# A change to a kernel

A Trainium2 kernel in raw Bass. Each change is traced through the code before it is run; then its result is given, and at the end why.

## The inputs

From the reference program:

~~~python
kernel_name = 'mk_decoder_postln_d2_seqx_r8_44b737'
~~~

The reference program's inputs, by name, type and shape:

~~~text
x: float32 [32, 64, 256]
ctx_1024: float32 [32, 64, 128]
mask_BxS2_bf1: bool [32, 64]
L0_attn_Wq: float32 [256, 256]
L0_attn_Wk: float32 [16, 256]
L0_attn_Wv: float32 [16, 256]
L0_attn_Wo: float32 [256, 256]
L0_xattn_Wq: float32 [256, 2048]
L0_xattn_Wk: float32 [128, 2048]
L0_xattn_Wv: float32 [128, 2048]
L0_xattn_Wo: float32 [2048, 256]
L0_xattn_gq: float32 [128]
L0_xattn_gk: float32 [128]
L0_ffn_w_gate: int8 [256, 1024]
L0_ffn_w_up: int8 [256, 1024]
L0_ffn_w_down: int8 [1024, 256]
L0_ffn_s_gate: float32 [1024]
L0_ffn_s_up: float32 [1024]
L0_ffn_s_down: float32 [256]
L1_attn_Wq_c: float32 [256, 64]
L1_attn_Wq_up: float32 [64, 2048]
L1_attn_Wk: float32 [256, 128]
L1_attn_Wv: float32 [256, 128]
L1_attn_W_comp: float32 [4096, 128]
L1_attn_q_norm_w: float32 [128]
L1_attn_k_norm_w: float32 [128]
L1_attn_sink: float32 [16]
L1_attn_Wg: float32 [4, 512, 256]
L1_attn_Wo: float32 [1024, 256]
L1_xattn_Wq: float32 [256, 2048]
L1_xattn_Wk: float32 [128, 1024]
L1_xattn_Wv: float32 [128, 1024]
L1_xattn_Wo: float32 [2048, 256]
L1_ffn_wq_gate: int32 [704, 256]
L1_ffn_s_gate: float32 [704]
L1_ffn_wq_up: int32 [704, 256]
L1_ffn_s_up: float32 [704]
L1_ffn_wq_down: int32 [256, 704]
L1_ffn_s_down: float32 [256]
~~~

## The kernel

This version passes the check below. Parts that the changes do not touch are left out, as marked.

~~~python
from contextlib import ExitStack
import concourse.bass as bass
from concourse import mybir
F32 = mybir.dt.float32
BF16 = mybir.dt.bfloat16
I32 = mybir.dt.int32
I8 = mybir.dt.int8
U8 = mybir.dt.uint8
ALU = mybir.AluOpType
ACT = mybir.ActivationFunctionType
AX = mybir.AxisListType
P = 128
B, T, D = 32, 64, 256
NT = B * T // P
NC = 4
CT = NT // NC
CN = CT * P
CB = CN // T
KD = D // P
H = 16
HD = 128
NU = H // 2
NB = 4
W1 = T + NB
# ... lines 25 to 31 left out
        self.eng, self.sem, self.base, self.n, self.it, self.per = eng, sem, 0, 0, None, 0
    def enter(self, it, per):
        self.it, self.per, self.n = it, per, 0
# ... lines 35 to 38 left out
    def then(self, ins):
        ins.then_inc(self.sem, 1)
        if self.it is None:
            self.base += 1
            self.eng.wait_ge(self.sem, self.base)
        else:
            self.n += 1
            self.eng.wait_ge(self.sem, self.it * self.per + (self.base + self.n))
def build(nc, a, out):
    ctx = ExitStack()
    with ctx:
        def sb(name, shape, dt=F32):
            return ctx.enter_context(nc.sbuf_tensor(name, shape, dt))
        def sem(name):
            return ctx.enter_context(nc.semaphore(name))
        X = sb("X", [P, NT, D])
# ... lines 55 to 61 stand in the diff
        WU = sb("WU", [P, 8192])
        E = sb("E", [P, 2, 2, CT, W1])
        PT = sb("PT", [P, 2 * CN])
        OT = sb("OT", [P, 2, 2 * CN])
        Y = sb("Y", [P, CT, D])
        ident = sb("ident", [P, P])
        identb = sb("identb", [P, P], BF16)
# ... lines 69 to 73 left out
        cos1 = sb("cos1", [64, T])
# ... lines 75 to 80 stand in the diff
        rowsB = sb("rowsB", [P, 2, D])
        kwB = sb("kwB", [32, HD])
# ... lines 83 to 90 stand in the diff
        cb = sb("cb", [P, 2, CT, NB + 1])
        bst = sb("bst", [P, CT, 6])
        mv = sb("mv", [P, CT, 2])
        std = sb("std", [P, CT])
        rstd = sb("rstd", [P, CT])
        ckv = sb("ckv", [32, HD])
        ckt = sb("ckt", [32, HD])
        cks = sb("cks", [32, 4])
        eps5, eps6, eps6b = sb("eps5", [P, 1]), sb("eps6", [P, 1]), sb("eps6b", [P, 1])
        ps = ctx.enter_context(nc.psum_tensor("ps", [P, 8, CN], F32))
        gq_c, gk_c, gqk_c = cols[:, 0:1], cols[:, 1:2], cols[:, 2:3]
        qw_c, kw_c, qkw_c = cols[:, 3:4], cols[:, 4:5], cols[:, 5:6]
        sg0, su0 = cols[:, 6:14], cols[:, 14:22]
        sg1, su1 = cols[:, 22:28], cols[:, 28:34]
        def view(region, at, *shape):
            n = 1
            for s in shape:
                n *= s
            v = region[:, at:at + n]
            if len(shape) == 2:
                v = v.rearrange("p (a b) -> p a b", b=shape[1])
            if len(shape) == 3:
                v = v.rearrange("p (a b c) -> p a b c", b=shape[1], c=shape[2])
            return v
        xq_w = view(R1, 0, KD, H * HD)
        xk_w = view(R1, 4096, H * HD)
# ... lines 117 to 125 stand in the diff
        f1g_w = view(R1, 0, KD, FF1N)
# ... lines 127 to 148 left out
        qT = view(WL, 0, H, CN)
        kT = view(WU, 0, H, CN)
        krms, krs = PT[:, 0:CN], PT[:, CN:2 * CN]
        SQ, KSQ = (OT[:, j, :].rearrange("p (s m) -> p s m", s=2) for j in range(2))
        qcT = view(WU, 0, CN)
        keysT = view(WU, 512, CB, W1)
        vals = view(WU, 1056, CB, HD)
        l1t1, l1t2, l1k = (view(WU, 2080 + CN * j, CN) for j in range(3))
        q1T = view(WU, 0, 2, 2 * CN)
        e0 = view(WL, 2816, 2, CN)
        SQr = [l1t1, l1t2]
        silu_b = view(WL, 0, 2, CN)
        hidT = view(WL, 1024, 2, CN)
        d_x, d_const, d_a0, d_x0, d_x0o, d_f0 = (sem(n) for n in ("d_x", "d_const", "d_a0", "d_x0", "d_x0o", "d_f0"))
        d_l1, d_l1o, d_x1o, d_f1, d_ctx, d_ck, d_out = (
            sem(n) for n in ("d_l1", "d_l1o", "d_x1o", "d_f1", "d_ctx", "d_ck", "d_out"))
# ... lines 165 to 171 stand in the diff
            def __init__(s, n):
                s.q_mm, s.q_ready, s.s_done, s.s_free, s.sub, s.tanh, s.exp, s.cexp = (
# ... lines 174 to 189 stand in the diff
        f_down = [sem("f0_down"), sem("f1_down")]
        def bank(i, n=CN):
            return ps[:, i, 0:n]
# ... lines 193 to 197 left out
        def _(sp):
            def load(dst, src, s):
                sp.dma_start(dst, src).then_inc(s, 16)
# ... lines 201 to 218 left out
            for dst, name in ((sg1, "f1_sg"), (su1, "f1_su")):
                load(dst[:, 0:5], a[name], d_const)
# ... lines 221 to 226 stand in the diff
            for j in range(2):
# ... lines 228 to 233 left out
            load(xq_w, a["x0_q"].rearrange("(k p) n -> p k n", p=P), d_x0)
# ... lines 235 to 241 stand in the diff
                load_ctx(c)
# ... lines 243 to 251 stand in the diff
            load(g_wo, a["l1_o"].rearrange("(m p) n -> p m n", p=P), d_l1o)
            with sp.Fori(0, NC) as c:
                sp.wait_ge(l_ckv, c + 1)
# ... lines 255 to 267 left out
            with sp.Fori(1, NC) as c:
                sp.wait_ge(y_done, c + 4 * NC)
                load_ctx(c)
            with sp.Fori(0, NC) as c:
# ... lines 272 to 278 stand in the diff
            def fetch(L, c):
# ... lines 280 to 317 left out
        def _(pe):
# ... lines 319 to 326 left out
            def score(U, u, n, lhs, rhs, w, mask=None):
# ... lines 328 to 336 left out
                last.then_inc(U.s_done, 1)
            def turn(U, u, n, w):
# ... lines 339 to 358 stand in the diff
                    for t in range(CT):
                        last = mm(Yp[:, t, :], OT[:, u % 2, h * CN + t * P:h * CN + (t + 1) * P], wo(2 * u + h),
                                  start=(u == 0 and h == 0 and t % 2 == 0), stop=(u == NU - 1 and h == 1),
                                  skip_group_check=True)
# ... lines 363 to 438 left out
            with pe.Fori(0, NC) as c:
                transposes(1, c)
# ... lines 441 to 453 stand in the diff
                        if h >= 2:
                            pe.wait_ge(x_qcp, c * H + h - 1)
                            pe.wait_ge(x_qsq, c * H + h - 1)
# ... lines 457 to 459 left out
                        if h >= 2:
                            pe.wait_ge(x_krdy, c * H + h - 1)
                        mm(bank(2 + h % 2), xk_w[:, h * HD:(h + 1) * HD], ctxT[:], start=True, stop=True).then_inc(x_kmm, 1)
                    if h >= 1:
# ... lines 464 to 470 stand in the diff
                        score(U1, u, n, lambda h, b: qT[:, 2 * u + h, b * T:(b + 1) * T],
                              lambda h, b: kT[:, 2 * u + h, b * T:(b + 1) * T], T)
                    if 1 <= u <= NU:
                        turn(U1, u - 1, n - 1, T)
# ... lines 475 to 481 stand in the diff
                    nj = len(sizes)
# ... lines 483 to 504 left out
            for h in range(H):
                if h >= 2:
                    pe.wait_ge(fuse_cp, H + h - 1)
                for k in range(KD):
                    last = mm(bank(h % 2, D), g_wgT[:, 2 * (h // 4) + k, (h % 4) * P:(h % 4 + 1) * P],
# ... lines 510 to 526 stand in the diff
                                  start=(m == 0 and k == 0), stop=(m == 15 and k == 1))
                last.then_inc(l_ckmm, 1)
# ... lines 529 to 538 left out
                pe.transpose(ps[:, 3, 0:32], ckv[:], ident[0:32, 0:32]).then_inc(l_ckT, 1)
                pe.wait_ge(l_keys, 2 * c + 2)
                pe.wait_ge(l_v, c + 1)
# ... lines 542 to 563 stand in the diff
                        score(U3, u, n, lambda h, b: qT[:, 2 * u + h, b * T:(b + 1) * T], lambda h, b: keysT[:, b, :], W1)
# ... lines 565 to 578 left out
            with pe.Fori(0, NC) as c:
# ... lines 580 to 589 left out
                for u in range(NU + 2):
# ... lines 591 to 595 left out
                    if 1 <= u <= NU:
                        turn(U4, u - 1, n - 1, T)
# ... lines 598 to 604 stand in the diff
            ffn(1, 5, FF1_SIZES, f1g_w, f1u_w, f1d_w)
        @block.scalar
        def _(act):
            act_ = act.activation
            def xt_copy(L, c):
                act.wait_ge(xt_psum, c + L * NC + 2)
# ... lines 611 to 622 stand in the diff
                for i in range(2):
                    act.wait_ge(a0_mm, c * 3 + i + 1)
                    act_(q0T[:, i, :], bank((2, 0)[i]), ACT.Copy).then_inc(a0_q, 1)
                for u in range(NU + 1):
# ... lines 627 to 630 left out
                    if u >= 1:
                        act.wait_ge(U0.t_done, n)
                        if u >= 2:
# ... lines 634 to 639 stand in the diff
            with act.Fori(0, NC) as c:
                xt_copy(1, c)
                for h in range(H + 1):
                    if h < H:
# ... lines 644 to 647 left out
                        act.wait_ge(x_kmm, c * H + h + 1)
                        if h >= 2:
                            act.wait_ge(x_ksum, c * H + h - 1)
# ... lines 651 to 661 stand in the diff
                        act.wait_ge(U1.sub, n + 1)
# ... lines 663 to 668 stand in the diff
                with act.Fori(0, NC) as c:
# ... lines 670 to 681 left out
            with act.Fori(0, NC) as c:
                xt_copy(3, c)
                act.wait_ge(l_qcmm, c + 1)
                act_(qcT[0:64, :], ps[0:64, 2, :], ACT.Copy).then_inc(l_qc, 1)
                act.wait_ge(l_kmm, c + 1)
                act_(l1k, bank(0), ACT.Square).then_inc(l_ksq, 1)
# ... lines 688 to 704 stand in the diff
                        act.wait_ge(U3.s_free, n + 1)
                        act_(E[:, u % 2, :, :, 0:T], E[:, u % 2, :, :, 0:T], ACT.Tanh, scale=1.0 / 50.0).then_inc(U3.tanh, 1)
                        act.wait_ge(U3.tanh, n + 1)
                        for h in range(2):
                            act_(E[:, u % 2, h, :, 0:T], E[:, u % 2, h, :, 0:T], ACT.Exp, scale=50.0,
                                 bias=sinkneg[:, 2 * u + h:2 * u + h + 1]).then_inc(U3.exp, 1)
                        act.wait_ge(U3.sub, n + 1)
# ... lines 712 to 717 stand in the diff
                act_(x1a_w[:, KD * h:KD * h + KD, :], ps[:, 0, 0:D].rearrange("p (k m) -> p k m", k=KD), ACT.Copy).then_inc(a_own, 1)
                act_(x1vo_w[:, h, :], ps[:, 1, 0:D], ACT.Copy).then_inc(fuse_cp, 1)
            with act.Fori(0, NC) as c:
                xt_copy(4, c)
                def q_copy(u, n):
# ... lines 723 to 725 left out
                    act_(q1T[:, u % 2, :].rearrange("p (h m) -> p h m", h=2), two(0), ACT.Copy).then_inc(U4.q_ready, 1)
                q_copy(0, c * NU)
                for u in range(NU + 1):
                    n = c * NU + u
                    if u < NU:
                        act.wait_ge(U4.s_free, n + 1)
                        act_(E[:, u % 2, :, :, 0:T], E[:, u % 2, :, :, 0:T], ACT.Exp, scale=HD ** -0.5).then_inc(U4.exp, 1)
                    if u >= 1:
# ... lines 734 to 739 stand in the diff
        def _(v):
            order = Order(v, v_own)
            tt, ts_, red = v.tensor_tensor, v.tensor_scalar, v.tensor_reduce
            def layer_norm(L, c, scale_row=None):
# ... lines 744 to 753 left out
                for t in range(CT):
                    v.tensor_copy(sm[:, 0:1], eps5[:])
# ... lines 756 to 778 stand in the diff
            order.then(v.memset(eps6b[:], 1e-6 * HD))
# ... lines 780 to 793 left out
            with v.Fori(0, NC) as c:
# ... lines 795 to 804 left out
                for u in range(NU):
# ... lines 806 to 808 left out
                    b8 = lambda x: x.unsqueeze(2).broadcast_to([P, 8, T])
                    v.wait_ge(U0.s_done, n + 1)
                    order.then(red(mx[:], s, AX.X, ALU.max))
# ... lines 812 to 826 stand in the diff
                layer_norm(0, c)
            order.leave(NC)
            def softmax_front(U, u, n, scale=None):
                s = ps[:, 2:4, 0:CT * T].rearrange("p h (t k) -> p h t k", k=T)
                e = E[:, u % 2, :, :, 0:T]
                v.wait_ge(U.s_done, n + 1)
                order.then(red(mx[:].rearrange("p (h t) -> p h t", h=2), s, AX.X, ALU.max))
                if u >= 2:
                    v.wait_ge(U.t_done, n - 1)
                tt(e, s, bc(mx[:]), ALU.subtract).then_inc(U.s_free, 1)
                if scale is not None:
                    v.wait_ge(U.s_free, n + 1)
                    tt(e, e, scale, ALU.mult).then_inc(U.sub, 1)
            def softmax_back(U, u, n, any_=None):
                e = E[:, u % 2, :, :, 0:T]
                v.wait_ge(U.exp, n + 1)
                order.then(red(sm[:].rearrange("p (h t) -> p h t", h=2), e, AX.X, ALU.add))
                order.then(v.reciprocal(rs[:], sm[:]))
                if any_ is not None:
# ... lines 846 to 874 stand in the diff
            def ffn(i, L, sizes, su, row):
                nj = len(sizes)
                with v.Fori(0, NC) as c:
                    order.enter(c, 1 + LN_N)
                    for j, m in enumerate(sizes):
# ... lines 880 to 882 left out
                        v.scalar_tensor_tensor(out=hidT[0:m, j % 2, :], in0=ps[0:m, 2 + j % 2, :], scalar=su[0:m, j:j + 1],
                                               in1=silu_b[0:m, j % 2, :], op0=ALU.mult, op1=ALU.mult).then_inc(f_hid[i], 1)
                    layer_norm(L, c, rowsB[:, i, :])
                order.leave(NC)
# ... lines 887 to 923 stand in the diff
                        s = ps[:, 2:4, 0:CT * W1].rearrange("p h (t k) -> p h t k", k=W1)
                        e, sw = E[:, u % 2], E[:, u % 2, :, :, 0:T]
# ... lines 926 to 932 stand in the diff
                                          blockmask[:].unsqueeze(1).broadcast_to([P, CT, NB]), ALU.add))
                        order.then(v.tensor_copy(cb[:, :, :, NB:NB + 1].rearrange("p h t k -> p h (t k)"),
# ... lines 935 to 942 stand in the diff
                        order.then(red(sm[:].rearrange("p (h t) -> p h t", h=2), sw, AX.X, ALU.add))
# ... lines 944 to 947 left out
                        v.wait_ge(U3.cexp, n + 1)
# ... lines 949 to 955 stand in the diff
            with v.Fori(0, NC) as c:
                order.enter(c, NU * 4 + LN_N)
                for u in range(NU + 1):
# ... lines 959 to 968 stand in the diff
            ffn(1, 5, FF1_SIZES, su1, 1)
def tables():
# ... lines 971 to 979 left out
# ... lines 980 to 986 stand in the diff
# ... lines 987 to 989 left out
# ... lines 990 to 995 stand in the diff
# ... lines 996 to 998 left out
# ... lines 999 to 1012 stand in the diff
        "a0_k": np.tile(kT[:, straight], (1, 8)),
# ... lines 1014 to 1018 left out
# ... lines 1019 to 1026 stand in the diff
        "l1_gT": g["L1_attn_Wg"].transpose(0, 2, 1).reshape(4 * D, 4 * HD), "l1_o": g["L1_attn_Wo"],
# ... lines 1028 to 1044 left out
~~~

## The check

Each version is built for the chip and then run in the instruction-level simulator with its race detector on. The run must end, and the outputs must be finite and agree with the reference within bounds. A version can fail by a data race, a semaphore race, a deadlock, NaN or inf, wrong values, a read of memory that it has not written, or a refusal by the build. The simulator fills memory that was never written with NaN and refuses most reads of bytes that still belong to an earlier tile.

## Change 1, to the kernel above

~~~diff
--- before.py
+++ after.py
@@ -55,7 +55,7 @@
         Xc = sb("Xc", [P, CT, D])
         XT = sb("XT", [P, KD, CN])
         ctxT = sb("ctxT", [P, CN])
-        ctxN = sb("ctxN", [T, CB, P])
+        ctxN = sb("ctxN", [P, 4, P])
         R1 = sb("R1", [P, 12032])
         R2 = sb("R2", [P, 8224])
         WL = sb("WL", [P, 8192])
@@ -75,6 +75,7 @@
         sin1 = sb("sin1", [64, T])
         headmask = sb("headmask", [P, 8])
         ones = sb("ones", [P, P])
+        onehot = sb("onehot", [P, H, H])
         vmaskb = sb("vmaskb", [P, NT, T], BF16)
         anykey = sb("anykey", [P, NT])
         cols = sb("cols", [P, 40])
@@ -83,8 +84,8 @@
         sinkB = sb("sinkB", [P, H])
         sinkneg = sb("sinkneg", [P, H])
         sinkexp = sb("sinkexp", [P, H])
-        stat = sb("stat", [P, 64])
-        rq = sb("rq", [P, H, CT])
+        rrow = sb("rrow", [H, CN])
+        rq = sb("rq", [P, CT, H])
         mx = sb("mx", [P, 8])
         sm = sb("sm", [P, 8])
         rs = sb("rs", [P, 8])
@@ -117,9 +118,7 @@
         xvo_w = view(R1, 6144, H, D)
         cq_w = view(R1, 0, KD, 64)
         up_w = view(R1, 128, H, HD)
-        upr_w = view(R1, 2176, H, 64)
         k1_w = view(R1, 3200, KD, HD)
-        k1r_w = view(R1, 3456, KD, 64)
         v1_w = view(R1, 3584, KD, HD)
         comp_w = view(R1, 3840, 16 * KD, HD)
         go_w = view(R1, 7936, H, D)
@@ -165,7 +164,7 @@
         v_own, a_own, g_own = sem("v_own"), sem("a_own"), sem("g_own")
         const_v, const_g, const_a = sem("const_v"), sem("const_g"), sem("const_a")
         xc_ready, xt_psum, xt_ready = (sem(n) for n in ("xc_ready", "xt_psum", "xt_ready"))
-        y_done, y_read, ln_var, ln_std, ln_done = (sem(n) for n in ("y_done", "y_read", "ln_var", "ln_std", "ln_done"))
+        y_done, y_read, ln_var, ln_log, ln_std, ln_done = (sem(n) for n in ("y_done", "y_read", "ln_var", "ln_log", "ln_std", "ln_done"))
         fuse_mm, fuse_cp = sem("fuse_mm"), sem("fuse_cp")
         f0_cvt, f1_cvt = sem("f0_cvt"), sem("f1_cvt")
         class Unit:
@@ -174,16 +173,18 @@
                     sem(f"{n}_{w}") for w in ("q_mm", "q_ready", "s_done", "s_free", "sub", "tanh", "exp", "cexp"))
                 s.p_ready, s.t_done, s.pt_ready, s.v_done, s.ot_ready, s.o_done = (
                     sem(f"{n}_{w}") for w in ("p_ready", "t_done", "pt_ready", "v_done", "ot_ready", "o_done"))
+                s.ot_ready2 = sem(f"{n}_ot_ready2")
         U0, U1, U3, U4 = Unit("sa0"), Unit("xa0"), Unit("sa1"), Unit("xa1")
         a0_w, a0_mm, a0_q, a0_k, a0_v, a0_vbd, a0_kbd = (
             sem(f"a0_{w}") for w in ("w", "mm", "q", "k", "v", "vbd", "kbd"))
-        x_qmm, x_kmm, x_qsq, x_qcp, x_ksq, x_ksum, x_krms, x_krdy, x_qsum, x_qrms, x_rq = (
-            sem(f"x_{w}") for w in ("qmm", "kmm", "qsq", "qcp", "ksq", "ksum", "krms", "krdy", "qsum", "qrms", "rq"))
-        (l_qcmm, l_qc, l_kmm, l_vmm, l_ckmm, l_ksq, l_ksum, l_krms, l_krest, l_keys, l_v, l_ckss, l_ckstd, l_ckv, l_ckT,
-         l_qmm, l_qsq, l_qrest, l_qhalf, l_qrdy, l_qsum, l_qrms, l_rq) = (
-            sem(f"l_{w}") for w in ("qcmm", "qc", "kmm", "vmm", "ckmm", "ksq", "ksum", "krms", "krest", "keys", "v",
-                                    "ckss", "ckstd", "ckv", "ckT", "qmm", "qsq", "qrest", "qhalf", "qrdy", "qsum",
-                                    "qrms", "rq"))
+        x_qmm, x_kmm, x_qsq, x_qcp, x_ksq, x_ksum, x_kln, x_krs, x_krdy, x_qsum = (
+            sem(f"x_{w}") for w in ("qmm", "kmm", "qsq", "qcp", "ksq", "ksum", "kln", "krs", "krdy", "qsum"))
+        r_ln, r_row, r_T, r_rq = (sem(f"r_{w}") for w in ("ln", "row", "T", "rq"))
+        (l_qcmm, l_qc, l_kmm, l_vmm, l_ckmm, l_ksq, l_ksum, l_kln, l_krs, l_keys, l_v, l_ckss, l_ckln, l_ckrs, l_ckv,
+         l_ckT, l_qmm, l_qsq, l_qrest, l_qhalf, l_qrdy, l_qsum) = (
+            sem(f"l_{w}") for w in ("qcmm", "qc", "kmm", "vmm", "ckmm", "ksq", "ksum", "kln", "krs", "keys", "v",
+                                    "ckss", "ckln", "ckrs", "ckv", "ckT", "qmm", "qsq", "qrest", "qhalf", "qrdy",
+                                    "qsum"))
         f_mm = [sem("f0_mm"), sem("f1_mm")]
         f_silu = [sem("f0_silu"), sem("f1_silu")]
         f_hid = [sem("f0_hid"), sem("f1_hid")]
@@ -221,6 +222,7 @@
                 load(dst[0:64, 5:6], a[name + "_tail"], d_const)
             load(rowsB[:, 0, :], a["f0_sd"].partition_broadcast(P), d_const)
             load(rowsB[:, 1, :], a["f1_sd"].partition_broadcast(P), d_const)
+            load(onehot[:].rearrange("p h g -> p (h g)"), a["c_onehot"].partition_broadcast(P), d_const)
             load(kwB[:], a["kw_row"].partition_broadcast(32), d_const)
             load(sinkB[:], a["sink"].partition_broadcast(P), d_const)
             mk = a["mask"].rearrange("(t two) k -> two t k", two=2)
@@ -235,7 +237,7 @@
             load(xk_w, a["x0_k"], d_x0)
             def load_ctx(c):
                 sp.dma_start(ctxT[:], a["ctxT"][:, bass.ts(c, CN)]).then_inc(d_ctx, 16)
-                sp.dma_start(ctxN[:], a["ctx"][bass.ts(c, CB)].rearrange("b t n -> t b n")).then_inc(d_ctx, 16)
+                sp.dma_start(ctxN[:], a["ctx"][bass.ds(c, 1)].rearrange("a p (g n) -> p (a g) n", n=P)).then_inc(d_ctx, 16)
             load_ctx(0)
             with sp.Fori(1, NC) as c:
                 sp.wait_ge(y_done, c + NC)
@@ -243,9 +245,7 @@
             sp.wait_ge(y_done, 2 * NC)
             load(cq_w, a["l1_qc"].rearrange("(k p) n -> p k n", p=P), d_l1)
             load(up_w[0:64], a["l1_up"].rearrange("p (h n) -> p h n", n=HD), d_l1)
-            load(upr_w[0:64], a["l1_upr"].rearrange("p (h n) -> p h n", n=64), d_l1)
             load(k1_w, a["l1_k"].rearrange("(k p) n -> p k n", p=P), d_l1)
-            load(k1r_w, a["l1_kr"].rearrange("(k p) n -> p k n", p=P), d_l1)
             load(v1_w, a["l1_v"].rearrange("(k p) n -> p k n", p=P), d_l1)
             load(comp_w, a["l1_comp"].rearrange("(m p) n -> p m n", p=P), d_l1)
             load(g_wgT, a["l1_gT"].rearrange("(m p) n -> p m n", p=P), d_l1o)
@@ -272,7 +272,7 @@
                 sp.wait_ge(ln_done, c + 5 * NC + 1)
                 sp.dma_start(out[bass.ts(c, CT)].rearrange("t p d -> p t d"), X[:, bass.ts(c, CT), :]).then_inc(d_out, 16)
             sp.wait_ge(d_out, 16 * NC)
-        N_CONST = 16 * (1 + 6 + 4 + 2 + 4 + 2 + 1 + 1 + 2)
+        N_CONST = 16 * (1 + 1 + 6 + 4 + 2 + 4 + 2 + 1 + 1 + 2)
         @block.gpsimd
         def _(g):
             order = Order(g, g_own)
@@ -339,20 +339,40 @@
                 pe.wait_ge(U.p_ready, n + 1)
                 if u >= 1:
                     pe.wait_ge(U.ot_ready, n)
-                mm(ps[:, 4, 0:1], ident[:], ones[:, 0:1], start=True, stop=True)
+                    pe.wait_ge(U.ot_ready2, n)
+                mm(ps[:, 4, 0:1], identb[:], identb[:, 0:1], start=True, stop=True)
                 for h in range(2):
-                    for t in range(CT):
-                        last = pe.transpose(ps[0:w, 4 + h, t * P:(t + 1) * P], E[:, u % 2, h, t, 0:w], ident[:])
+                    if w == T:
+                        for g in range(2):
+                            last = pe.transpose(ps[:, 4 + h, g * P:(g + 1) * P], E[:, u % 2, h, 2 * g:2 * g + 2, 0:T], ident[:])
+                    else:
+                        for t in range(CT):
+                            last = pe.transpose(ps[0:w, 4 + h, t * P:(t + 1) * P], E[:, u % 2, h, t, 0:w], ident[:])
                 last.then_inc(U.t_done, 1)
-            def weigh(U, u, n, w, values):
+            def weigh(U, u, n, w, values=None):
                 pe.wait_ge(U.pt_ready, n + 1)
                 for b in range(CB):
-                    o = ps[:, 4 + b // 4, :].rearrange("p (h m) -> p h m", h=2)[:, :, (b % 4) * T:(b % 4 + 1) * T]
-                    last = mm(o, values(b), PT[0:w, :].rearrange("p (h m) -> p h m", h=2)[:, :, b * T:(b + 1) * T],
-                              start=True, stop=True, skip_group_check=True)
+                    t, j = b // 2, b % 2
+                    o = ps[:, 4 + t % 2, :].rearrange("p (h m) -> p h m", h=2)[:, :, (t // 2 * 2 + j) * T:(t // 2 * 2 + j + 1) * T]
+                    if w == T:
+                        r = T * (t % 2)
+                        pr = PT[r:r + T, 0:CN].rearrange("p (h m) -> p h m", h=2)[:, :, t // 2 * P + j * T:t // 2 * P + (j + 1) * T]
+                        val = ctxN[r:r + T, t // 2 * 2 + j, :]
+                    else:
+                        pr = PT[0:w, :].rearrange("p (h m) -> p h m", h=2)[:, :, b * T:(b + 1) * T]
+                        val = values(b)
+                    last = mm(o, val, pr, start=True, stop=True, skip_group_check=True)
                 last.then_inc(U.v_done, 1)
+            def q_rms(n, k):
+                pe.wait_ge(r_row, n + k * NC + 1)
+                mm(ps[:, 4, 0:1], identb[:], identb[:, 0:1], start=True, stop=True)
+                for t in range(CT):
+                    last = pe.transpose(ps[:, 4, t * H:(t + 1) * H], rrow[:, t * P:(t + 1) * P], ident[0:H, 0:H])
+                last.then_inc(r_T, 1)
+                pe.wait_ge(r_rq, n + k * NC + 1)
             def project(U, L, c, u, n, wo):
                 pe.wait_ge(U.ot_ready, n + 1)
+                pe.wait_ge(U.ot_ready2, n + 1)
                 if u == 0:
                     pe.wait_ge(y_read, c + L * NC + 1)
                 for h in range(2):
@@ -441,13 +461,11 @@
                 pe.wait_ge(d_ctx, c * 32 + 32)
                 def sums(h):
                     pe.wait_ge(x_qsq, c * H + h + 1)
-                    for t in range(CT):
-                        last = mm(ps[:, 4, h * CT + t:h * CT + t + 1], SQ[:, h % 2, t * P:(t + 1) * P], ones[:, 0:1],
-                                  start=True, stop=True, skip_group_check=True)
-                    last.then_inc(x_qsum, 1)
+                    mm(ps[0:H, 4, :], onehot[:, h, :], SQ[:, h % 2, :], start=h == 0, stop=h == H - 1,
+                       skip_group_check=True).then_inc(x_qsum, 1)
                     pe.wait_ge(x_ksq, c * H + h + 1)
                     if h >= 1:
-                        pe.wait_ge(x_krms, c * H + h)
+                        pe.wait_ge(x_kln, c * H + h)
                     mm(bank(5), ones[:], KSQ[:, h % 2, :], start=True, stop=True).then_inc(x_ksum, 1)
                 for h in range(H + 1):
                     if h < H:
@@ -464,7 +482,7 @@
                         sums(h - 1)
                 pe.wait_ge(x_krdy, c * H + H)
                 pe.wait_ge(x_qcp, c * H + H)
-                pe.wait_ge(x_qrms, c + 1)
+                q_rms(c, 0)
                 for u in range(NU + 2):
                     n = c * NU + u
                     if u < NU:
@@ -475,7 +493,7 @@
                     if u >= 2:
                         project(U1, 1, c, u - 2, n - 2, lambda h: xvo_w[:, h, :])
                     if 1 <= u <= NU:
-                        weigh(U1, u - 1, n - 1, T, lambda b: ctxN[:, b, :])
+                        weigh(U1, u - 1, n - 1, T)
             def ffn(i, L, sizes, wg, wu, wd):
                 with pe.Fori(0, NC) as c:
                     transposes(L, c)
@@ -510,17 +528,16 @@
                               g_wo[:, 2 * (h // 4) + k, :], start=k == 0, stop=k == 1)
                 last.then_inc(fuse_mm, 1)
             pe.wait_ge(fuse_cp, 2 * H)
-            pe.wait_ge(d_l1, 16 * 7)
+            pe.wait_ge(d_l1, 16 * 5)
             with pe.Fori(0, NC) as c:
                 transposes(3, c)
                 for k in range(KD):
                     last = mm(ps[0:64, 2, :], cq_w[:, k, :], XT[:, k, :], start=k == 0, stop=k == 1)
                 last.then_inc(l_qcmm, 1)
                 for k in range(KD):
-                    mm(bank(0), k1_w[:, k, :], XT[:, k, :], start=k == 0, stop=k == 1)
-                for k in range(KD):
-                    last = mm(ps[0:64, 1, :], k1r_w[:, k, :], XT[:, k, :], start=k == 0, stop=k == 1)
-                last.then_inc(l_kmm, 1)
+                    last = mm(bank(0), k1_w[:, k, :], XT[:, k, :], start=k == 0, stop=k == 1)
+                    if k == 1:
+                        last.then_inc(l_kmm, 1)
                 for m in range(16):
                     for k in range(KD):
                         last = mm(ps[0:32, 3, 0:HD], XT[:, k, m:CN:16], comp_w[:, KD * m + k, :],
@@ -542,22 +559,19 @@
                 pe.wait_ge(d_ck, 16 * CB * c + 16 * CB)
                 def qsums(h):
                     pe.wait_ge(l_qsq, c * H + h + 1)
-                    for t in range(CT):
-                        last = mm(ps[:, 4, h * CT + t:h * CT + t + 1], SQ[:, h % 2, t * P:(t + 1) * P], ones[:, 0:1],
-                                  start=True, stop=True, skip_group_check=True)
-                    last.then_inc(l_qsum, 1)
+                    mm(ps[0:H, 4, :], onehot[:, h, :], SQ[:, h % 2, :], start=h == 0, stop=h == H - 1,
+                       skip_group_check=True).then_inc(l_qsum, 1)
                 for h in range(H + 1):
                     if h < H:
-                        if h >= 2:
-                            pe.wait_ge(l_qhalf, c * H + h - 1)
-                            pe.wait_ge(l_qrest, c * H + h - 1)
-                        mm(bank(h % 2), up_w[0:64, h, :], qcT[0:64, :], start=True, stop=True)
-                        mm(ps[0:64, 2 + h % 2, :], upr_w[0:64, h, :], qcT[0:64, :], start=True, stop=True).then_inc(l_qmm, 1)
+                        if h >= 4:
+                            pe.wait_ge(l_qhalf, c * H + h - 3)
+                            pe.wait_ge(l_qrest, c * H + h - 3)
+                        mm(bank(h % 4), up_w[0:64, h, :], qcT[0:64, :], start=True, stop=True).then_inc(l_qmm, 1)
                     if h >= 1:
                         qsums(h - 1)
                 pe.wait_ge(l_qrdy, c * H + H)
                 pe.wait_ge(l_qrest, c * H + H)
-                pe.wait_ge(l_qrms, c + 1)
+                q_rms(c, 1)
                 for u in range(NU + 2):
                     n = c * NU + u
                     if u < NU:
@@ -598,7 +612,7 @@
                     if u < NU - 1:
                         query(u + 1, n + 1)
                     if 1 <= u <= NU:
-                        weigh(U4, u - 1, n - 1, T, lambda b: ctxN[:, b, :])
+                        weigh(U4, u - 1, n - 1, T)
                     if u >= 2:
                         project(U4, 4, c, u - 2, n - 2, lambda h: x1vo_w[:, h, :])
             pe.wait_ge(f1_cvt, 2)
@@ -611,12 +625,27 @@
                 act_(XT[:], two(0), ACT.Copy).then_inc(xt_ready, 1)
             def ln_sqrt(L, c):
                 act.wait_ge(ln_var, c + L * NC + 1)
-                act_(std[:], mv[:, :, 1], ACT.Sqrt).then_inc(ln_std, 1)
+                act_(std[:], mv[:, :, 1], ACT.Ln).then_inc(ln_log, 1)
+                act.wait_ge(ln_log, c + L * NC + 1)
+                act_(rstd[:], std[:], ACT.Exp, scale=-0.5).then_inc(ln_std, 1)
             def unit_copy(U, u, n, w):
                 act.wait_ge(U.t_done, n + 1)
                 if u >= 1:
                     act.wait_ge(U.v_done, n)
-                act_(PT[0:w, :].rearrange("p (h m) -> p h m", h=2), ps[0:w, 4:6, :], ACT.Copy).then_inc(U.pt_ready, 1)
+                if w == T:
+                    act_(PT[:, 0:CN].rearrange("p (h m) -> p h m", h=2), ps[:, 4:6, 0:2 * P], ACT.Copy).then_inc(U.pt_ready, 1)
+                else:
+                    act_(PT[0:w, :].rearrange("p (h m) -> p h m", h=2), ps[0:w, 4:6, :], ACT.Copy).then_inc(U.pt_ready, 1)
+            def out_copy(U, u, n, per):
+                act.wait_ge(U.v_done, n + 1)
+                if u >= 2:
+                    act.wait_ge(U.o_done, per)
+                dst = OT[:, u % 2, :].rearrange("p (h g q m) -> p q h g m", h=2, g=2, q=2)[:, 1]
+                act_(dst, ps[:, 5, :].rearrange("p (h g m) -> p h g m", h=2, g=2), ACT.Copy).then_inc(U.ot_ready2, 1)
+            def q_rms(n, k, scale, bias):
+                act_(rrow[:], ps[0:H, 4, :], ACT.Ln, scale=scale, bias=bias).then_inc(r_ln, 1)
+                act.wait_ge(r_ln, n + k * NC + 1)
+                act_(rrow[:], rrow[:], ACT.Exp, scale=-0.5).then_inc(r_row, 1)
             act.wait_ge(const_v, 1)
             with act.Fori(0, NC) as c:
                 xt_copy(0, c)
@@ -634,6 +663,7 @@
                             act.wait_ge(U0.v_done, n - 1)
                         act_(PT[:, 0:CN], bank(4), ACT.Copy).then_inc(U0.pt_ready, 1)
                 ln_sqrt(0, c)
+            act.preload_act_table_set("natural_log_exp_and_others")
             for h in range(H):
                 act.wait_ge(fuse_mm, h + 1)
                 act_(xvo_w[:, h, :], bank(h % 2, D), ACT.Copy).then_inc(fuse_cp, 1)
@@ -651,11 +681,13 @@
                         act_(KSQ[:, h % 2, :], bank(2 + h % 2), ACT.Square).then_inc(x_ksq, 1)
                     if h >= 1:
                         act.wait_ge(x_ksum, c * H + h)
+                        act_(krms, bank(5), ACT.Ln, scale=1.0 / HD, bias=eps5[:, 0:1]).then_inc(x_kln, 1)
+                        act.wait_ge(x_kln, c * H + h)
                         if h >= 2:
                             act.wait_ge(x_krdy, c * H + h - 1)
-                        act_(krms, bank(5), ACT.Sqrt, scale=1.0 / HD, bias=eps5[:, 0:1]).then_inc(x_krms, 1)
+                        act_(krs, krms, ACT.Exp, scale=-0.5).then_inc(x_krs, 1)
                 act.wait_ge(x_qsum, c * H + H)
-                act_(stat[:], ps[:, 4, 0:H * CT], ACT.Sqrt, scale=1.0 / HD, bias=eps5[:, 0:1]).then_inc(x_qrms, 1)
+                q_rms(c, 0, 1.0 / HD, eps5[0:H, 0:1])
                 for u in range(NU + 1):
                     n = c * NU + u
                     if u < NU:
@@ -663,6 +695,7 @@
                         act_(E[:, u % 2, :, :, 0:T], E[:, u % 2, :, :, 0:T], ACT.Exp, scale=HD ** -0.5).then_inc(U1.exp, 1)
                     if u >= 1:
                         unit_copy(U1, u - 1, n - 1, T)
+                        out_copy(U1, u - 1, n - 1, c * (NU - 1) + u - 2)
                 ln_sqrt(1, c)
             def ffn(i, L, sizes, sg):
                 nj = len(sizes)
@@ -688,17 +721,21 @@
                 act.wait_ge(l_ckmm, c + 1)
                 act_(ckt[:], ps[0:32, 3, 0:HD], ACT.Square, accum_out=cks[:, 0:1]).then_inc(l_ckss, 1)
                 act.wait_ge(l_ckss, c + 1)
-                act_(cks[:, 1:2], cks[:, 0:1], ACT.Sqrt, scale=1.0 / HD, bias=eps6[0:32, 0:1]).then_inc(l_ckstd, 1)
+                act_(cks[:, 1:2], cks[:, 0:1], ACT.Ln, scale=1.0 / HD, bias=eps6[0:32, 0:1]).then_inc(l_ckln, 1)
+                act.wait_ge(l_ckln, c + 1)
+                act_(cks[:, 2:3], cks[:, 1:2], ACT.Exp, scale=-0.5).then_inc(l_ckrs, 1)
                 act.wait_ge(l_ksum, c + 1)
-                act_(l1k, bank(2), ACT.Sqrt, scale=1.0 / HD, bias=eps6[:, 0:1]).then_inc(l_krms, 1)
+                act_(l1k, bank(2), ACT.Ln, scale=1.0 / HD, bias=eps6[:, 0:1]).then_inc(l_kln, 1)
+                act.wait_ge(l_kln, c + 1)
+                act_(l1k, l1k, ACT.Exp, scale=-0.5).then_inc(l_krs, 1)
                 for h in range(H):
                     act.wait_ge(l_qmm, c * H + h + 1)
                     if h >= 2:
                         act.wait_ge(l_qsum, c * H + h - 1)
-                    act_(SQ[:, h % 2, :], bank(h % 2), ACT.Square).then_inc(l_qsq, 1)
-                    act_(qT[64:P, h, :], ps[64:P, h % 2, :], ACT.Copy).then_inc(l_qrest, 1)
+                    act_(SQ[:, h % 2, :], bank(h % 4), ACT.Square).then_inc(l_qsq, 1)
+                    act_(qT[64:P, h, :], ps[64:P, h % 4, :], ACT.Copy).then_inc(l_qrest, 1)
                 act.wait_ge(l_qsum, c * H + H)
-                act_(stat[:], ps[:, 4, 0:H * CT], ACT.Sqrt, bias=eps6b[:, 0:1]).then_inc(l_qrms, 1)
+                q_rms(c, 1, 1.0, eps6b[0:H, 0:1])
                 for u in range(NU + 1):
                     n = c * NU + u
                     if u < NU:
@@ -712,6 +749,7 @@
                         act_(cb[:], cb[:], ACT.Exp).then_inc(U3.cexp, 1)
                     if u >= 1:
                         unit_copy(U3, u - 1, n - 1, W1)
+                        out_copy(U3, u - 1, n - 1, c * (NU - 1) + u - 2)
                 ln_sqrt(3, c)
             for h in range(H):
                 act.wait_ge(fuse_mm, 2 * H + h + 1)
@@ -734,6 +772,8 @@
                         unit_copy(U4, u - 1, n - 1, T)
                     if u < NU - 1:
                         q_copy(u + 1, n + 1)
+                    if u >= 1:
+                        out_copy(U4, u - 1, n - 1, c * (NU - 1) + u - 2)
                 ln_sqrt(4, c)
             ffn(1, 5, FF1_SIZES, sg1)
         @block.vector
@@ -756,23 +796,21 @@
                     order.then(v.bn_aggr(mv[:, t, :], bst[:, t, :]))
                 ts_(mv[:, :, 1], mv[:, :, 1], LN_EPS, None, ALU.add).then_inc(ln_var, 1)
                 v.wait_ge(ln_std, c + L * NC + 1)
-                order.then(v.reciprocal(rstd[:], std[:]))
                 for t in range(CT):
                     ins = ts_(X[:, bass.ds(c * CT + t, 1), :].rearrange("p a d -> p (a d)"), Y[:, t, :], mv[:, t, 0:1], rstd[:, t:t + 1], ALU.subtract, ALU.mult)
                     if t < CT - 1:
                         order.then(ins)
                 ins.then_inc(ln_done, 1)
                 v.wait_ge(ln_done, c + L * NC + 1)
-            LN_N = 4 + 4 + 1 + 3
+            LN_N = 4 + 4 + 3
             def bc(small, k=T, a_=2, b_=CT):
                 return small.rearrange("p (a b) -> p a b", a=a_).unsqueeze(3).broadcast_to([P, a_, b_, k])
             def out_copy(U, u, n, per):
                 v.wait_ge(U.v_done, n + 1)
                 if u >= 2:
                     v.wait_ge(U.o_done, per)
-                src = ps[:, 4:6, :].rearrange("p q (h m) -> p q h m", h=2)
-                dst = OT[:, u % 2, :].rearrange("p (h q m) -> p q h m", h=2, q=2)
-                return v.tensor_copy(dst, src).then_inc(U.ot_ready, 1)
+                dst = OT[:, u % 2, :].rearrange("p (h g q m) -> p q h g m", h=2, g=2, q=2)[:, 0]
+                v.tensor_copy(dst, ps[:, 4, :].rearrange("p (h g m) -> p h g m", h=2, g=2)).then_inc(U.ot_ready, 1)
             v.wait_ge(d_const, N_CONST)
             v.memset(eps5[:], 1e-5).then_inc(y_read, 1)
             order.then(v.memset(eps6[:], 1e-6))
@@ -812,15 +850,15 @@
                     if u >= 2:
                         v.wait_ge(U0.t_done, n - 1)
                     tt(e, s, b8(mx[:]), ALU.subtract).then_inc(U0.sub, 1)
+                    v.wait_ge(U0.exp, n + 1)
+                    order.then(red(sm[:], e, AX.X, ALU.add))
+                    order.then(v.reciprocal(rs[:], sm[:]))
+                    tt(e, e, b8(rs[:]), ALU.mult).then_inc(U0.p_ready, 1)
                     if u >= 1:
                         v.wait_ge(U0.v_done, n)
                         if u >= 3:
                             v.wait_ge(U0.o_done, c * (NU - 1) + u - 2)
                         v.tensor_copy(OT[:, (u - 1) % 2, 0:P], ps[:, 5, 0:P]).then_inc(U0.ot_ready, 1)
-                    v.wait_ge(U0.exp, n + 1)
-                    order.then(red(sm[:], e, AX.X, ALU.add))
-                    order.then(v.reciprocal(rs[:], sm[:]))
-                    tt(e, e, b8(rs[:]), ALU.mult).then_inc(U0.p_ready, 1)
                 v.wait_ge(U0.v_done, c * NU + NU)
                 v.wait_ge(U0.o_done, c * (NU - 1) + NU - 2)
                 v.tensor_copy(OT[:, (NU - 1) % 2, 0:P], ps[:, 5, 0:P]).then_inc(U0.ot_ready, 1)
@@ -846,29 +884,29 @@
                     order.then(tt(rs[:].rearrange("p (h t) -> p h t", h=2), rs[:].rearrange("p (h t) -> p h t", h=2),
                                   any_, ALU.mult))
                 tt(e, e, bc(rs[:]), ALU.mult).then_inc(U.p_ready, 1)
+            def rq_copy(n, k):
+                v.wait_ge(r_T, n + k * NC + 1)
+                v.tensor_copy(rq[:].rearrange("p t h -> p (t h)"), ps[:, 4, 0:CT * H]).then_inc(r_rq, 1)
+                v.wait_ge(r_rq, n + k * NC + 1)
+            def rq_of(u, w):
+                return rq[:, :, 2 * u:2 * u + 2].rearrange("p t h -> p h t").unsqueeze(3).broadcast_to([P, 2, CT, w])
             with v.Fori(0, NC) as c:
-                order.enter(c, H + NU * 3 + LN_N)
+                order.enter(c, NU * 3 + LN_N)
                 for h in range(H + 1):
                     if h < H:
                         v.wait_ge(x_qsq, c * H + h + 1)
                         v.tensor_copy(qT[:, h, :], bank(h % 2)).then_inc(x_qcp, 1)
                     if h >= 1:
-                        v.wait_ge(x_krms, c * H + h)
-                        order.then(v.reciprocal(krs, krms))
+                        v.wait_ge(x_krs, c * H + h)
                         v.scalar_tensor_tensor(out=kT[:, h - 1, :], in0=bank(2 + (h - 1) % 2), scalar=gqk_c, in1=krs,
                                                op0=ALU.mult, op1=ALU.mult).then_inc(x_krdy, 1)
-                        v.wait_ge(x_krdy, c * H + h)
-                v.wait_ge(x_qrms, c + 1)
-                v.reciprocal(rq[:].rearrange("p h t -> p (h t)"), stat[:]).then_inc(x_rq, 1)
-                v.wait_ge(x_rq, c + 1)
+                rq_copy(c, 0)
                 for u in range(NU + 1):
                     n = c * NU + u
                     if u < NU:
-                        softmax_front(U1, u, n, rq[:, 2 * u:2 * u + 2, :].unsqueeze(3).broadcast_to([P, 2, CT, T]))
-                        if u >= 1:
-                            out_copy(U1, u - 1, n - 1, c * (NU - 1) + u - 2)
+                        softmax_front(U1, u, n, rq_of(u, T))
                         softmax_back(U1, u, n)
-                    else:
+                    if u >= 1:
                         out_copy(U1, u - 1, n - 1, c * (NU - 1) + u - 2)
                 layer_norm(1, c)
             order.leave(NC)
@@ -887,37 +925,35 @@
             ffn(0, 2, [P] * FF0, su0, 0)
             v.wait_ge(const_a, 1)
             with v.Fori(0, NC) as c:
-                order.enter(c, 6 + NU * 12 + LN_N)
+                order.enter(c, 4 + NU * 12 + LN_N)
                 cosb = cos1[:].unsqueeze(1).broadcast_to([64, CB, T])
                 sinb = sin1[:].unsqueeze(1).broadcast_to([64, CB, T])
                 r3 = lambda x: x.rearrange("p (b t) -> p b t", t=T)
                 v.wait_ge(l_ksq, c + 1)
                 order.then(tt(r3(l1t1[0:64, :]), r3(ps[0:64, 0, :]), cosb, ALU.mult))
-                order.then(tt(r3(l1t2[0:64, :]), r3(ps[0:64, 1, :]), sinb, ALU.mult))
+                order.then(tt(r3(l1t2[0:32, :]), r3(ps[32:64, 0, :]), sinb[32:64], ALU.mult))
+                order.then(tt(r3(l1t2[32:64, :]), r3(ps[0:32, 0, :]), sinb[0:32], ALU.mult))
+                v.tensor_copy(l1t1[64:P, :], ps[64:P, 0, :])
                 order.then(tt(l1t1[0:64, :], l1t1[0:64, :], l1t2[0:64, :], ALU.add))
-                order.then(v.tensor_copy(l1t1[64:P, :], ps[64:P, 0, :]))
-                v.wait_ge(l_ckstd, c + 1)
-                order.then(v.reciprocal(cks[:, 2:3], cks[:, 1:2]))
+                v.wait_ge(l_ckrs, c + 1)
                 v.scalar_tensor_tensor(out=ckv[:], in0=ps[0:32, 3, 0:HD], scalar=cks[:, 2:3], in1=kwB[:],
                                        op0=ALU.mult, op1=ALU.mult).then_inc(l_ckv, 1)
                 v.wait_ge(l_vmm, c + 1)
                 v.tensor_copy(vals[0:T, :, :], ps[0:T, 4:6, :].rearrange("p q (b n) -> p (q b) n", n=HD)).then_inc(l_v, 1)
-                v.wait_ge(l_krms, c + 1)
-                order.then(v.reciprocal(l1t2, l1k))
-                v.scalar_tensor_tensor(out=keysT[:, :, 0:T], in0=r3(l1t1), scalar=qkw_c, in1=r3(l1t2),
+                v.wait_ge(l_krs, c + 1)
+                v.scalar_tensor_tensor(out=keysT[:, :, 0:T], in0=r3(l1t1), scalar=qkw_c, in1=r3(l1k),
                                        op0=ALU.mult, op1=ALU.mult).then_inc(l_keys, 1)
                 v.wait_ge(l_ckT, c + 1)
                 ts_(keysT[:, :, T:W1], ps[:, 3, 0:32].rearrange("p (b n) -> p b n", n=NB), qw_c, None, ALU.mult).then_inc(l_keys, 1)
                 for h in range(H):
-                    v.wait_ge(l_qmm, c * H + h + 1)
                     if h >= 2:
                         v.wait_ge(l_qrdy, c * H + h - 1)
                     v.wait_ge(l_qsq, c * H + h + 1)
-                    tt(r3(qT[0:64, h, :]), r3(ps[0:64, h % 2, :]), cosb, ALU.mult)
-                    tt(r3(SQr[h % 2][0:64, :]), r3(ps[0:64, 2 + h % 2, :]), sinb, ALU.mult).then_inc(l_qhalf, 1)
-                v.wait_ge(l_qrms, c + 1)
-                v.reciprocal(rq[:].rearrange("p h t -> p (h t)"), stat[:]).then_inc(l_rq, 1)
-                v.wait_ge(l_rq, c + 1)
+                    i = h % 4
+                    tt(r3(qT[0:64, h, :]), r3(ps[0:64, i, :]), cosb, ALU.mult)
+                    tt(r3(SQr[h % 2][0:32, :]), r3(ps[32:64, i, :]), sinb[32:64], ALU.mult)
+                    tt(r3(SQr[h % 2][32:64, :]), r3(ps[0:32, i, :]), sinb[0:32], ALU.mult).then_inc(l_qhalf, 1)
+                rq_copy(c, 1)
                 for u in range(NU + 1):
                     n = c * NU + u
                     if u < NU:
@@ -926,7 +962,7 @@
                         v.wait_ge(U3.s_done, n + 1)
                         if u >= 2:
                             v.wait_ge(U3.t_done, n - 1)
-                        tt(e, s, rq[:, 2 * u:2 * u + 2, :].unsqueeze(3).broadcast_to([P, 2, CT, W1]), ALU.mult).then_inc(U3.s_free, 1)
+                        tt(e, s, rq_of(u, W1), ALU.mult).then_inc(U3.s_free, 1)
                         v.wait_ge(U3.s_free, n + 1)
                         for h in range(2):
                             order.then(tt(cb[:, h, :, 0:NB], e[:, h, :, T:W1],
@@ -935,8 +971,6 @@
                                                  sinkB[:, 2 * u:2 * u + 2].unsqueeze(2).broadcast_to([P, 2, CT])))
                         order.then(red(mx[:].rearrange("p (h t) -> p h t", h=2), cb[:], AX.X, ALU.max))
                         tt(cb[:], cb[:], bc(mx[:], NB + 1), ALU.subtract).then_inc(U3.sub, 1)
-                        if u >= 1:
-                            out_copy(U3, u - 1, n - 1, c * (NU - 1) + u - 2)
                         v.wait_ge(U3.exp, 2 * n + 2)
                         for h in range(2):
                             order.then(tt(sw[:, h], sw[:, h], keep[:].unsqueeze(1).broadcast_to([P, CT, T]), ALU.mult))
@@ -949,7 +983,7 @@
                         order.then(red(mx[:].rearrange("p (h t) -> p h t", h=2), cb[:], AX.X, ALU.add))
                         order.then(v.reciprocal(sm[:], mx[:]))
                         tt(e[:, :, :, T:W1], cb[:, :, :, 0:NB], bc(sm[:], NB), ALU.mult).then_inc(U3.p_ready, 1)
-                    else:
+                    if u >= 1:
                         out_copy(U3, u - 1, n - 1, c * (NU - 1) + u - 2)
                 layer_norm(3, c)
             order.leave(NC)
@@ -959,10 +993,8 @@
                     n = c * NU + u
                     if u < NU:
                         softmax_front(U4, u, n)
-                        if u >= 1:
-                            out_copy(U4, u - 1, n - 1, c * (NU - 1) + u - 2)
                         softmax_back(U4, u, n, anykey[:, bass.ts(c, CT)].unsqueeze(1).broadcast_to([P, 2, CT]))
-                    else:
+                    if u >= 1:
                         out_copy(U4, u - 1, n - 1, c * (NU - 1) + u - 2)
                 layer_norm(4, c)
             order.leave(NC)
@@ -980,7 +1012,7 @@
     sign0 = np.where(part % 8 < 4, f(-1), f(1))
     th1 = (f(1.0) / f(10000.0) ** (np.arange(0, 64, 2, dtype=f) / f(64))).astype(f)
     fr1 = (th1[:, None] * pos[None, :]).astype(f)
-    sign1 = np.where(np.arange(64) < 32, f(-1), f(1))
+    sign1 = np.where(np.arange(64) < 32, f(1), f(-1))
     return {
         "c_ident": np.eye(P, dtype=f),
         "c_causal": np.where(seen, f(0), f(NEG)).astype(f),
@@ -990,6 +1022,7 @@
         "c_sin0": (np.sin(fr0)[np.arange(D) // 16, part % 4] * sign0).astype(f),
         "c_cos1": np.cos(fr1)[np.arange(64) % 32].astype(f),
         "c_sin1": (np.sin(fr1)[np.arange(64) % 32] * sign1[:, None]).astype(f),
+        "c_onehot": np.eye(H, dtype=f).reshape(-1),
         "c_headmask": (np.arange(P)[:, None] // 16 == np.arange(8)[None, :]).astype(f),
     }
 def layouts(i):
@@ -999,14 +1032,13 @@
     partner = np.array([1, 3, 5, 7, 0, 2, 4, 6, 9, 11, 13, 15, 8, 10, 12, 14])
     heads = 16 * np.arange(H)[:, None]
     qT, kT = g["L0_attn_Wq"].T, g["L0_attn_Wk"].T
-    swap = np.concatenate([np.arange(32, 64), np.arange(0, 32)])
     up = g["L1_attn_Wq_up"]
     col = lambda x: x.reshape(-1, 1)
     row = lambda x: x.reshape(-1)
     words = lambda x: np.ascontiguousarray(x).view(np.int32)
     arrays = {
         "x": g["x"].reshape(NT, P, D),
-        "ctx": g["ctx_1024"],
+        "ctx": g["ctx_1024"].reshape(NC, 2, 2, 2, T, P).transpose(0, 2, 4, 1, 3, 5).reshape(NC, P, 4 * P),
         "ctxT": g["ctx_1024"].reshape(B * T, P).T,
         "mask": g["mask_BxS2_bf1"].view(np.uint8),
         "a0_q": np.concatenate([qT[:, (heads + straight).ravel()], qT[:, (heads + partner).ravel()]], 0),
@@ -1019,8 +1051,7 @@
         "f0_g": words(g["L0_ffn_w_gate"]), "f0_u": words(g["L0_ffn_w_up"]), "f0_d": words(g["L0_ffn_w_down"]),
         "f0_sg": g["L0_ffn_s_gate"].reshape(FF0, P).T, "f0_su": g["L0_ffn_s_up"].reshape(FF0, P).T, "f0_sd": row(g["L0_ffn_s_down"]),
         "l1_qc": g["L1_attn_Wq_c"], "l1_up": up,
-        "l1_upr": up.reshape(64, H, HD)[:, :, swap].reshape(64, H * 64),
-        "l1_k": g["L1_attn_Wk"], "l1_kr": g["L1_attn_Wk"][:, swap], "l1_v": g["L1_attn_Wv"],
+        "l1_k": g["L1_attn_Wk"], "l1_v": g["L1_attn_Wv"],
         "l1_comp": g["L1_attn_W_comp"],
         "qw": col(g["L1_attn_q_norm_w"]), "kw": col(g["L1_attn_k_norm_w"]), "kw_row": row(g["L1_attn_k_norm_w"]),
         "sink": row(g["L1_attn_sink"]),
~~~

### Trace

1. Hunks in order.
- `ctxN` becomes [P, 4, P]; `onehot` and `rrow` arrive, `stat` goes, and `rq` becomes [P, CT, H].
- The `upr_w` and `k1r_w` views go. Semaphores `ln_log`, `ot_ready2`, `x_kln`, `x_krs`, `r_*`, `l_kln`, `l_krs`, `l_ckln`, `l_ckrs` arrive.
- SP adds the `c_onehot` load, reshapes the ctx load and drops two l1 loads. N_CONST rises by 16.
- PE: paired transposes, row-split `weigh`, `q_rms`, one-hot sums in bank 4, a four-bank query ring in U3.
- ACT: Ln plus Exp replaces Sqrt, `out_copy` reads bank 5, and a table set is preloaded.
- DVE: reciprocals go, the rope reads a shifted PSUM half, `out_copy` reads bank 4 and moves later.
- Host: the sin1 sign, `c_onehot` and the ctx layout change.

2. Counts. `d_l1` has loads cq, up, k1, v1, comp = 5, matching `16 * 5`. N_CONST gains one term for one load. `load_ctx` still makes two DMAs, so `c * 32 + 32` holds. LN_N loses the one reciprocal. U1 loses H `krs` reciprocals, so `NU * 3 + LN_N`. U3 has four `order.then` before the units (l1t1, two l1t2, add), matching 4. The closed-form waits agree.

3. Space: ctxN -2048, onehot +1024, rrow +2048, stat -256, so +768 bytes. The allocations in lines 69 to 73 are left out, so no total can be formed.

4. ctx layout. Host axes are (c, g, q, j, k, n), transposed to (c, q, k, g, j, n). Batch b = 4g + 2q + j, t = 2g + q. `ctxN[r:r + T, t // 2 * 2 + j, :]` with r = 64q picks partitions q*64+k and slot 2g+j. For b=5: t=2, j=1, r=0, slot 3; the host puts g=1, q=0, j=1 there. The load merges `(a g)` with a of size 1; whether the rearrange accepts that rests on the builder.

5. Paired transpose. `E[:, u % 2, h, 2 * g:2 * g + 2, 0:T]` has 2*64 = 128 columns, giving 128 output partitions, row q*64+k, at bank 4+h, column g*128+p. The copy takes `ps[:, 4:6, 0:2 * P]` into PT at h*256 + g*128 + p, and `weigh` reads rows r:r+64 at t//2*128 + j*64. These agree. The two-dimensional free pattern fits an operand of element steps along a partition.

6. Do the row tiles collide? The Trainium skill's PSUM page says different row tiles must not write one bank at once. In `weigh`, r=0 goes with t even and bank 4; r=64 goes with t odd and bank 5. They never share a bank. Operands `val` and `pr` start on the same partitions. Matmuls complete in program order, so `last.then_inc(U.v_done, 1)` covers both. For U3 (w=68) full rows are used from partition 0.

7. Output gather. Bank 4+q holds h*256 + g*128 + j*64. OT's `(h g q m)` has m=128, hence h*512 + g*256 + q*128, which is h*512 + t*128 as `project` reads. DVE takes q=0 from bank 4, ACT q=1 from bank 5. `turn` for u>=1 waits on both `ot_ready` and `ot_ready2`; the last unit of a chunk is covered by `project`. OT reuse: at u'=2, both wait `o_done` at c*(NU-1)+1, so project 0 is done.

8. Could moving `out_copy` deadlock? U1, u=1: PE scores 1, turns 0, weighs 0. ACT does exp 1, PT copy 0, out copy 0. DVE does front 1, back 1 (exp 1 needs no out copy), then out copy 0. At u=2 PE's turn 1 needs p_ready 2 and both ot counts at 1, all supplied. Project 0 follows at u=2, before out copy 2 at DVE u=3. At u=NU all three drain; PE does project NU-1 at NU+1. U4: ACT copies query u+1 before its out copy, and PE issues `query(u + 1, n + 1)` before `weigh`. No cycle there. In U0 the moved copy only advances p_ready; its v_done wait protects nothing that sm, rs or E uses.

9. One-hot sums: `ps[0:H, 4, :]` gets row h = the sum over partitions of SQ, start at h=0 only, and no other matmul touches bank 4 before the end. ACT Ln reads after qsum = c*H+16. Then r_row, transposes of [16,128] blocks into column t*16+h, r_T, DVE copy, r_rq, then PE goes on. `rq_of` reads the (t, h) order. Offsets k*NC separate the two phases, so counts run 1..4 and 5..8.

10. Query ring in U3: head 4 into bank 0 waits `c * H + h - 3` = 1 on l_qhalf and l_qrest, so head 0 has been read. Heads 2 and 3 use banks 2 and 3, last read by the ACT Ln on the key sums and the DVE `keysT[:, :, T:W1]` copy; `pe.wait_ge(l_keys, 2 * c + 2)` follows both, the Ln through l_krs. DVE reads 0:64 after l_qsq while ACT copies 64:P: different quadrants.

11. Rope: output 0:32 needs -x[32:64]*sin; sin1[32:64] now carries -1. Output 32:64 uses x[0:32] with +1. The two inputs start together, one in PSUM and one in SBUF, so no pair of SBUF inputs is mismatched. The unsignalled copy into `l1t1[64:P]` precedes the add that `order.then` waits for on strict-FIFO DVE.

12. Ln/Exp: exp(-0.5 ln v) is the reciprocal root, and every argument has eps added. Each Exp waits on its Ln. `rstd` is read after ln_std and rewritten only after a new ln_var. `l1k` is read after l_krs and lies outside SQr.

13. Is krms overwritten early? Ln(h) follows Exp(h-1), which reads krms. For 2<=h<H, x_kmm h+1 required x_krdy h-1, hence Exp done. At h=H=16 the x_ksum wait reaches only x_kln 15, so no semaphore covers Exp(15). Both instructions are on ACT, a strict FIFO, and the earlier one's reads stream ahead of the later one's writes. That is a write after a read within one engine; the Trainium skill reports staleness for read-after-write only. It stays a residual risk with the detector. krs itself waits x_krdy h-1, which closes its overwrite.

14. `preload_act_table_set` names a set holding exp and ln. Its acceptance cannot be read from the printed lines.

15. Weighing: no certain fault appears. The riskiest new access is the two-row-tile `weigh`, closed by `ps[:, 4 + t % 2, :]` pairing with `r = T * (t % 2)`. Leftover doubts are the krms overwrite at h=16 and builder acceptance of the `(a g)` merge. The forecast is a pass.

Verdict before the run: it passes the check (chance of passing: 77 in 100).

### Result

The version was refused by the build.

~~~text
AssertionError: matmul: the stationary operand (lhsT) lowers to [[1088, 128], [68, 2], [1, 64]], which must be a [K, M] pattern with exactly one free dimension (got 3 dims including the partition dim); slice or rearrange lhsT so its free dims merge (the compiler back end: "RHS AP can only have one free dimension")
  line 1073, in kernel: build(nc, aps, out)
  line 317, in build: @block.tensor
  line 492, in _: turn(U1, u - 1, n - 1, T)
  line 347, in turn: last = pe.transpose(ps[:, 4 + h, g * P:(g + 1) * P], E[:, u % 2, h, 2 * g:2 * g + 2, 0:T], ident[:])
~~~

## Trying a fix

The build refuses the paired `pe.transpose` in `turn`, reached from unit U1. Its data operand is the stationary one and may have one free dimension. `E` is [P, 2, 2, CT, W1], so a partition row is 2*2*4*68 = 1088 elements, and two token tiles lie W1 = 68 apart. The new slice `2 * g:2 * g + 2, 0:T` takes 64 of each 68 and lowers to [68, 2], [1, 64], which cannot merge. The old transpose took one tile at a time. The repair must lay U1 and U4 probabilities out at a pitch of T, for every writer and reader. U3 needs the width W1, so `E` keeps its shape, and each of its two 544-element slots gets a dense 512-element view, slot bases unchanged. U4 uses the same `turn` and is mended too.

~~~diff
--- before.py
+++ after.py
@@ -62,4 +62,6 @@
         WU = sb("WU", [P, 8192])
         E = sb("E", [P, 2, 2, CT, W1])
+        EF = E[:].rearrange("p a h t k -> p a (h t k)")[:, :, 0:2 * CT * T]
+        ET = EF.rearrange("p a (h t k) -> p a h t k", h=2, k=T)
         PT = sb("PT", [P, 2 * CN])
         OT = sb("OT", [P, 2, 2 * CN])
@@ -345,5 +347,5 @@
                     if w == T:
                         for g in range(2):
-                            last = pe.transpose(ps[:, 4 + h, g * P:(g + 1) * P], E[:, u % 2, h, 2 * g:2 * g + 2, 0:T], ident[:])
+                            last = pe.transpose(ps[:, 4 + h, g * P:(g + 1) * P], EF[:, u % 2, (2 * h + g) * P:(2 * h + g + 1) * P], ident[:])
                     else:
                         for t in range(CT):
@@ -693,5 +695,5 @@
                     if u < NU:
                         act.wait_ge(U1.sub, n + 1)
-                        act_(E[:, u % 2, :, :, 0:T], E[:, u % 2, :, :, 0:T], ACT.Exp, scale=HD ** -0.5).then_inc(U1.exp, 1)
+                        act_(ET[:, u % 2], ET[:, u % 2], ACT.Exp, scale=HD ** -0.5).then_inc(U1.exp, 1)
                     if u >= 1:
                         unit_copy(U1, u - 1, n - 1, T)
@@ -768,5 +770,5 @@
                     if u < NU:
                         act.wait_ge(U4.s_free, n + 1)
-                        act_(E[:, u % 2, :, :, 0:T], E[:, u % 2, :, :, 0:T], ACT.Exp, scale=HD ** -0.5).then_inc(U4.exp, 1)
+                        act_(ET[:, u % 2], ET[:, u % 2], ACT.Exp, scale=HD ** -0.5).then_inc(U4.exp, 1)
                     if u >= 1:
                         unit_copy(U4, u - 1, n - 1, T)
@@ -867,5 +869,5 @@
             def softmax_front(U, u, n, scale=None):
                 s = ps[:, 2:4, 0:CT * T].rearrange("p h (t k) -> p h t k", k=T)
-                e = E[:, u % 2, :, :, 0:T]
+                e = ET[:, u % 2]
                 v.wait_ge(U.s_done, n + 1)
                 order.then(red(mx[:].rearrange("p (h t) -> p h t", h=2), s, AX.X, ALU.max))
@@ -877,5 +879,5 @@
                     tt(e, e, scale, ALU.mult).then_inc(U.sub, 1)
             def softmax_back(U, u, n, any_=None):
-                e = E[:, u % 2, :, :, 0:T]
+                e = ET[:, u % 2]
                 v.wait_ge(U.exp, n + 1)
                 order.then(red(sm[:].rearrange("p (h t) -> p h t", h=2), e, AX.X, ALU.add))
~~~

Block 2 * h + g of the dense view holds tiles 2 * g and 2 * g + 1 of head h, as one run of 128 elements, so the stationary operand has one free dimension. No semaphore, count or allocation changes, and the two slots stay disjoint. The risks are a left-out line that touches `E` in U1 or U4, and faults that the refusal hid: `preload_act_table_set` and the detector's view of the `krms` overwrite. Chance of passing: 72 in 100.

The patched version failed with a data race.

~~~text
RaceCondition: Single-core race (core 0)
WRITE(PT) without proper synchronization with prior op READ(PT) which is Activation instruction #163, but this WRITE is only synchronized with Activation instructions through #162.
Prior Instruction I-3031 : ACT Activation wait:S[x_krdy]>=R[Activation_tmp_2993] out=[dt.float32@PT_set+512:[[1024, 128], [1, 512]]] in=[dt.float32@PT_set:[[1024, 128], [1, 512]], 0, -0.5, 0] func=ActivationFunctionType.Exp  update:S[x_krs]++1
Current Instruction I-3033 : ACT Activation wait:S[x_ksum]>=R[Activation_tmp_3019] out=[dt.float32@PT_set:[[1024, 128], [1, 512]]] in=[dt.float32@ps_set+2560:[[4096, 128], [1, 512]], dt.float32@eps5_set:[[1, 128], [1, 1]], 0.0078125, 0] func=ActivationFunctionType.Ln  update:S[x_kln]++1
~~~

### A second try, on top of the first

The first fault is gone: the version builds and runs, and a second fault that the refusal hid now shows. Step 13 described it and took engine order as enough. The prior instruction, I-3031, Activation #163, is `act_(krs, krms, ACT.Exp, scale=-0.5)`, which reads `PT` at offset 0. The current one, I-3033, is the next head's Ln, which writes `krms` there and is synchronized only through #162. Up to h = 15 the wait on `x_kmm` implies `x_krdy` at h - 1, hence that Exp. At h = H no product is issued, and the `x_ksum` wait reaches only the preceding Ln through `x_kln`. The change put both on ACT without a wait for the Exp. The Ln needs a wait on `x_krs` at h - 1. The printed `std`, `rrow`, `cks` and `l1k` pairs are ordered by later round trips through other engines.

~~~diff
--- before.py
+++ after.py
@@ -684,4 +684,6 @@
                     if h >= 1:
                         act.wait_ge(x_ksum, c * H + h)
+                        if h >= 2:
+                            act.wait_ge(x_krs, c * H + h - 1)
                         act_(krms, bank(5), ACT.Ln, scale=1.0 / HD, bias=eps5[:, 0:1]).then_inc(x_kln, 1)
                         act.wait_ge(x_kln, c * H + h)
~~~

Before the Ln of step h, exactly c * H + h - 1 Exp instructions have been issued on ACT, so the wait is reachable and covers the last read of `krms`. At h = 1 the earlier chunk's Exp is ordered through `x_krdy`, the scores and the unit copies. Later increments of `x_krs` come from ACT after the wait, so no semaphore race arises. The remaining risk is a further race or a wrong value in the parts after this point: U3's query ring, its rope, and the out copies. Chance of passing: 73 in 100.

The patched version passed the check.

The run confirms the added wait on `x_krs` and, with it, the dense view for U1 and U4; it was not run on a chip. The patch cures both faults for the check and keeps every part of the change. From h = 2 to 15 the `x_kmm` wait already implies the new one, so it adds order only at h = 16, where the Ln can no longer overlap the preceding Exp. The detector's report is the only evidence that this order is needed; no run shows whether a chip would have met that overwrite. No further printed place shows either slip. That no left-out line touches `E` in U1 or U4 is supported only by the run that passed.

## Why change 1 failed

The deciding rule comes from the build's message: a stationary operand has one free dimension, so the parts that it takes from several tiles must merge into one evenly stepped run. The single-tile slice met it before the change.

The second rule is the race detector's, as its message shows for two ACT instructions: a write after a read on one engine needs a wait or an explicit drain that covers the read, and queue order alone is not accepted. Before the change the `x_krdy` wait stood ahead of the `krms` write and covered its reader, the reciprocal on DVE. The change moved that wait behind the Ln and made an ACT instruction the reader.

On a chip. The build refuses this version, so no program exists and nothing reaches a chip.

The trace in hindsight. Step 5 went wrong. It counted "2*64 = 128 columns" and closed with "The two-dimensional free pattern fits an operand of element steps along a partition". It took the general allowance for several element steps as holding for a stationary operand, and it never wrote out the strides.

The Trainium skill's TensorE page says that a transpose is a matmul with the data as one operand. The printed shapes show that the slice cannot collapse; knowledge of the builder's operand rule then decides the case.

Step 15 named the row-tile `weigh` as the riskiest access and omitted this operand altogether.

Step 13 found the second fault exactly, the `krms` overwrite at h = 16, but excused it by the strict FIFO of ACT and left it as a doubt. The first try's run got past the build and failed there. The other doubts, the `(a g)` merge and `preload_act_table_set`, did not come true.

To carry over. When a change widens a transpose or matmul stationary operand to cover several tiles, write out its lowered steps and counts and check that the free dimensions merge into one; a slice of two or more adjacent columns that is narrower than the padded tile pitch does not. When a trace finds that one compute instruction overwrites what an earlier one reads and no wait or explicit drain covers the read, even within one engine, forecast a race under the detector.
